# A change to a kernel

A Trainium2 kernel in raw Bass. Each change is traced through the code before it is run; then its result is given, and at the end why.

## The inputs

From the reference program:

~~~python
kernel_name = 'mk_conv_attn_hybrid_d2_conv_nchw384_bd3b13'
~~~

The reference program's inputs, by name, type and shape:

~~~text
x: float32 [8, 384, 32, 32]
L0_conv_norm_w: float32 [384]
L0_conv_in_proj_w: float32 [768, 384]
L0_conv_conv1d_w: float32 [384, 4]
L0_conv_conv1d_b: float32 [384]
L0_conv_x_proj_w: float32 [56, 384]
L0_conv_dt_proj_w: float32 [384, 24]
L0_conv_dt_proj_b: float32 [384]
L0_conv_A_log: float32 [384, 16]
L0_conv_D_param: float32 [384]
L0_conv_out_proj_w: float32 [384, 384]
L0_conv_scale_mod: float32 [1]
L0_conv_dw_w: float32 [384, 3, 3]
L0_conv_dw_b: float32 [384]
L0_conv_res_scale: float32 [1]
L1_attn_Wq: float32 [384, 384]
L1_attn_bq: float32 [384]
L1_attn_Wk: float32 [384, 384]
L1_attn_bk: float32 [384]
L1_attn_Wv: float32 [384, 384]
L1_attn_bv: float32 [384]
L1_attn_Wo: float32 [384, 384]
L1_attn_bo: float32 [384]
L1_ffn_c_fc_1: float32 [1536, 32]
L1_ffn_c_fc_2: float32 [1, 12]
L1_ffn_c_proj_1: float32 [32, 1536]
L1_ffn_c_proj_2: float32 [12, 1]
~~~

## The kernel

This version passes the check below. Parts that the changes do not touch are left out, as marked.

~~~python
from contextlib import ExitStack
import concourse.bass as bass
from concourse import mybir
F32 = mybir.dt.float32
BF16 = mybir.dt.bfloat16
ALU = mybir.AluOpType
ACT = mybir.ActivationFunctionType
AX = mybir.AxisListType.X
NB, C, HH, WW = 8, 384, 32, 32
L = HH * WW
KT = C // 128
HALF = L // 2
NS = 16
NTAP = 4
RANK = 24
NH, DH = 6, 64
QT = L // 128
FF = 1536
NF = FF // 128
KI = 32
WP = WW + 2
UP = L + 2 * (NTAP - 1)
ROWS = 2 * NS * KT
DROWS = NS * KT
VK = KT - 1
NG2 = 2 * NS
# ... lines 27 to 33 stand in the diff
NV = V_A + NS
GROUPS = []
for _h in range(0, NH, 2):
    for _g in (_h, _h + 1):
# ... lines 38 to 42 left out
NG = len(GROUPS)
NPJ = 20
FGRP = 3
NFG = NF // FGRP
# ... lines 47 to 82 left out
def hybrid_block(nc, x, chan, scal, k128, k32, w_in, w_x, w_dt, w_out, wq, wk, wv, wo, fc1, fc2, pr1, pr2, kept, bc_rows, out):
    with ExitStack() as ctx:
        def sb(name, shape, dt=F32):
            return ctx.enter_context(nc.sbuf_tensor(name, shape, dt))
        def sem(name):
            return ctx.enter_context(nc.semaphore(name))
# ... lines 89 to 112 left out
        zs = sb("zs", [128, KT, L])
        hb = [sb(f"hb{i}", [128, L]) for i in range(NHB)]
# ... lines 115 to 120 left out
        early = c_row[0][:, 0:256]
        xa = sb("xa", [128, KT, L])
# ... lines 123 to 128 left out
        xr_a, xr_b, xr_rest = pt[:, 0:HALF].bitcast(BF16), pt[:, HALF:L].bitcast(BF16), prob
# ... lines 130 to 144 left out
        lnx_of = [xn1, xn2]
# ... lines 146 to 152 left out
        pB = ctx.enter_context(nc.psum_tensor("pB", [128, 4, HALF], F32))
        pBC = [pB[:, 2 * i:2 * i + 2, :].rearrange("p b t -> p (b t)") for i in range(2)]
        pW = ctx.enter_context(nc.psum_tensor("pW", [128, 4, HALF], F32))
# ... lines 156 to 160 left out
        first_in, eps_set = sem("first_in"), sem("eps_set")
        consts_in, prep_act, prep_dve, prep_pe, prep_pool, fc_split = (
            sem(n) for n in ("consts_in", "prep_act", "prep_dve", "prep_pe", "prep_pool", "fc_split"))
        kept_set, xn_in, win_in, out_dma, kept_in = (
            sem(n) for n in ("kept_set", "xn_in", "win_in", "out_dma", "kept_in"))
        kept_add = [sem(f"kept_add{k}") for k in range(KT)]
        pad_zero, sq_ready, ms_ready, ms_log, rstd_ready, xn_ready, ip_ready, ip_evac = (
            sem(n) for n in ("pad_zero", "sq_ready", "ms_ready", "ms_log", "rstd_ready", "xn_ready", "ip_ready",
                             "ip_evac"))
        dw_step, tap_ready, tap_added, sig_ready, loc_ready, cd_ready, cv_ready, uc_ready, uc1_raw, uc1_ready, zs_ready = (
            sem(n) for n in ("dw_step", "tap_ready", "tap_added", "sig_ready", "loc_ready", "cd_ready", "cv_ready",
                             "uc_ready", "uc1_raw", "uc1_ready", "zs_ready"))
        xd_ready, xd_evac, yd_ready = (sem(n) for n in ("xd_ready", "xd_evac", "yd_ready"))
        dt_ready, sum_ready, sp_abs, sp_exp, sp_ready, delta_ready, du_ready = (
            sem(n) for n in ("dt_ready", "sum_ready", "sp_abs", "sp_exp", "sp_ready", "delta_ready", "du_ready"))
        skip_added = sem("skip_added")
# ... lines 177 to 182 stand in the diff
        q_in, k_in, v_in, op_in, o_in = (sem(n) for n in ("q_in", "k_in", "v_in", "op_in", "o_in"))
        pad_e, pad_o, qp_ready = (sem(n) for n in ("pad_e", "pad_o", "qp_ready"))
        yz_ready, op_ready, xa_ready = (sem(n) for n in ("yz_ready", "op_ready", "xa_ready"))
        ln_mean, ln_xc, ln_sq, ln_var, ln_log, ln_rs, ln_xn = (
            sem(n) for n in ("ln_mean", "ln_xc", "ln_sq", "ln_var", "ln_log", "ln_rs", "ln_xn"))
        pj_ready, pj_evac, s_ready, nmax_ready, p_ready, tr_ready, pt_ready, pv_done, rinv_ready, ctx_ready = (
# ... lines 189 to 194 stand in the diff
                             "x2_ready"))
        LOG_EXP = "natural_log_exp_and_others"
        def at(per, b, n):
            v = b * per + n
            return max(v, 0) if isinstance(v, int) else v
        def alone(b):
            return isinstance(b, int) and b == NB
        def scores_bank(b, n):
            return pBC[0] if alone(b) and n % 2 else pS
        def prob_bank(b, half):
            return pBC[1][:, half * HALF:(half + 1) * HALF] if alone(b) else pW[:, 2 + half, :]
        def halves(b, g):
            return (0, 1) if alone(b) or g % 2 == 0 else (1, 0)
# ... lines 208 to 214 stand in the diff
            return min(b + 2, NB) if isinstance(b, int) else b + 2
        def evacs(b):
            return 12 * NB if isinstance(b, int) and b >= NB - 1 else at(12, b + 1, 6)
        def ring(b):
            return 4 if alone(b) else 2
        def proj_bank(b, n):
            return pW[:, (n + 2) % 4 if alone(b) else n % 2, :]
        def proj_tile(n):
            return (n % KT, n // KT) if n < 6 else ((n - 14) // 2, n % 2)
        def wo_bank(n):
            return pW[:, n % 2 if n < 4 else n - 2, :]
        def prepares(b):
            return not (isinstance(b, int) and b >= NB - 1)
        def latest(b):
            return min(b, NB - 1) if isinstance(b, int) else b
# ... lines 230 to 237 left out
        def landed(r):
            return 16 * (r // KT + 1)
# ... lines 240 to 245 left out
        def _(sp):
# ... lines 247 to 278 left out
            def beside_rows(kind, n, b, more):
# ... lines 280 to 290 left out
                elif (kind, n) == ("scores", LAST[NH - 2] + 2):
                    sp.wait_ge(s_ready, at(NG, a, LAST[NH - 2] + 1))
                    load_weight(o_w, wo, o_in)
                elif (kind, n) == ("ctx_t", 0) and not alone(b) and not more:
                    sp.wait_ge(s_ready, at(NG, a, NG))
                    load_weight(k_w, wk, k_in)
                elif (kind, n) == ("ctx_t", 5) and more:
                    sp.wait_ge(ct_evac, at(6, a, 6))
                    sp.dma_start(ip_w, w_in.rearrange("(k p) e -> p k e", p=128)).then_inc(win_in, 16)
                elif (kind, n) == ("wo", 5) and not alone(b) and not more:
                    sp.wait_ge(wo_ready, at(6, a, 6))
                    load_weight(v_w, wv, v_in)
# ... lines 303 to 308 stand in the diff
            def iteration(b, layer0, layer1, more):
                if layer0:
                    sp.dma_start(kept[b], x[b]).then_inc(kept_set, 16)
# ... lines 312 to 314 left out
                    for g in range(2, NG2 + 2):
# ... lines 316 to 322 left out
                        if g == NS + 2 and more and not layer1:
                            sp.wait_ge(m1_done, at(ROWS, b, DROWS))
                            load_next(b + 1)
                        for r in range(KT * (g - 2), KT * (g - 1)):
                            for kind, n in beside(r, layer1, more):
                                beside_rows(kind, n, b, more)
                    sp.wait_ge(da_ready, at(ROWS, b, ROWS))
# ... lines 330 to 332 left out
                    if not more:
                        sp.wait_ge(op_ready, at(6, b, 6))
                        load_weight(q_w, wq, q_in)
                else:
                    for kind, n in ALONE:
# ... lines 338 to 344 stand in the diff
            sp.wait_ge(kept_in, 16 * NB)
            sp.wait_ge(q_in, 16 * NB)
            sp.wait_ge(k_in, 16 * NB)
            sp.wait_ge(v_in, 16 * NB)
            sp.wait_ge(op_in, 16 * NB)
            sp.wait_ge(o_in, 16 * NB)
        NFIRST, NCONST = 16 * 7, 16 * 8
        @block.tensor
        def _(pe):
# ... lines 354 to 362 left out
            def project(bank, w, cols, src, toks, done):
                for k in range(KT):
                    mm = pe.matmul(bank, w[:, k, cols], src[:, k, toks], start=(k == 0), stop=(k == KT - 1))
                mm.then_inc(done, 1)
            def in_project(b, lo, hi):
                for t in range(lo, hi):
# ... lines 369 to 379 left out
                    for k in range(KT):
                        mm = pe.matmul(bank, ip_w[:, k, 128 * m:128 * m + 128],
# ... lines 382 to 384 left out
            def causal(b, d, lo, hi):
                pe.wait_ge(cd_ready, (3 if b == 0 else 3 * b) if isinstance(b, int) else at(3, b, 0))
                for i in range(lo, hi):
# ... lines 388 to 400 left out
                    for j in range(NTAP):
                        off = (j if d == 0 else 2 * (NTAP - 1) - j) + c * HALF
                        mm = pe.matmul(pW[:, 2 + i % 2 if d else (i + 3) % 4, :], cd[m][:, 128 * j:128 * j + 128],
                                       up[:, m, off:off + HALF], start=(j == 0), stop=(j == NTAP - 1))
                    mm.then_inc(cv_ready, 1)
            def steps_in(b, d):
# ... lines 407 to 410 left out
                for c in range(2):
                    for k in range(KT):
                        mm = pe.matmul(pW[0:56, 2 * d + c, :], xp_w[:, k, :], uc[d][:, k, c * HALF:(c + 1) * HALF],
                                       start=(k == 0), stop=(k == KT - 1))
                mm.then_inc(xd_ready, 1)
            def out_project(b, lo, hi):
                for t in range(lo, hi):
                    m, c = t % KT, t // KT
                    if t == 0:
                        pe.wait_ge(yz_ready, at(3, b, 3))
                        pe.wait_ge(op_in, at(16, b, 16))
                        pe.wait_ge(x2_ready, at(2, b, 0))
                    if t < 4 and not (isinstance(b, int) and b == NB - 1):
                        pe.wait_ge(delta_ready, at(6, b + 1, 1 + t // 2))
                    elif t >= 4:
                        pe.wait_ge(xa_ready, at(6, b, t - 3))
                    project(out_bank(t), op_w, slice(128 * m, 128 * m + 128), zs,
                            slice(c * HALF, (c + 1) * HALF), op_ready)
            def average(bank, src, toks, done):
                for k in range(KT):
                    mm = pe.matmul(bank, ones_c, src[:, k, toks], start=(k == 0), stop=(k == KT - 1))
                mm.then_inc(done, 1)
            def step_size(b, d, k):
# ... lines 434 to 441 left out
                for c in range(2):
                    mm = pe.matmul(dt_bank[g][:, c * HALF:(c + 1) * HALF], dt_w[d][:, 128 * k:128 * k + 128],
                                   dtr[d][:, c * HALF:(c + 1) * HALF], start=True, stop=True)
                mm.then_inc(dt_ready, 1)
            def scores(b, n):
# ... lines 447 to 449 left out
                if alone(b):
                    pe.wait_ge(m2_done, at(ROWS, a, ROWS))
                    if n >= 2:
                        pe.wait_ge(p_ready, at(NG, a, n - 1))
                elif n:
                    pe.wait_ge(p_ready, at(NG, a, n))
                for h, i, c0 in GROUPS[n]:
# ... lines 457 to 464 left out
                    mm = pe.matmul(bank[:, end - 128:end], ident_bf[:, :], causal_bf[:, :], start=False, stop=True)
                mm.then_inc(s_ready, 1)
            def transpose_prob(b, g):
                a = b - 1
                pe.wait_ge(p_ready, at(NG, a, g + 1))
                for n, half in enumerate(halves(b, g)):
                    if g:
                        pe.wait_ge(pt_ready, at(2 * NG, a, 2 * g))
                    if g and n and not alone(b):
                        pe.wait_ge(ctx_ready, at(NG, a, g))
                    for j in range(4):
# ... lines 476 to 481 stand in the diff
                    causal(b, 1, n, n + 1)
                elif kind == "step_x":
                    steps_in(b, 1)
# ... lines 485 to 497 stand in the diff
                        average(pW[:, c, :], sq_of[n], slice(c * HALF, (c + 1) * HALF), ln_var)
                elif kind == "proj":
                    if n == 0:
# ... lines 501 to 505 left out
                    pe.wait_ge(ln_xn, at(2, a, 1 if n < (KT if alone(b) else 1) else 2))
# ... lines 507 to 513 left out
                    else:
                        j = n - 6
                        for k in range(KT):
                            mm = pe.matmul(bank[:, 0:C], xn1[:, k, 128 * j:128 * j + 128], v_w[:, k, :],
                                           start=(k == 0), stop=(k == KT - 1))
                        mm.then_inc(pj_ready, 1)
# ... lines 520 to 530 left out
                elif kind == "values":
                    if n:
                        g = n - 1
                        if alone(b):
                            pe.wait_ge(ctx_ready, at(NG, a, g))
                        for m, half in enumerate(halves(b, g)):
                            pe.wait_ge(pt_ready, at(2 * NG, a, 2 * g + 1 + m))
                            part = [(t, h, j, c0 + 128 * j) for t, (h, i, c0) in enumerate(GROUPS[g])
                                    for j in range(i + 1) if (c0 + 128 * j) // HALF == half]
                            for q, (t, h, j, col) in enumerate(part):
                                mm = pe.matmul(value_bank(b, g)[:, DH * t:DH * t + DH], pt[:, col:col + 128],
                                               vtok[:, j, DH * h:DH * h + DH], start=(m == 0 and q == 0),
                                               stop=(m == 1 and q == len(part) - 1))
                        mm.then_inc(pv_done, 1)
                elif kind == "ctx_t":
                    m, c = n % KT, n // KT
                    pe.wait_ge(ctx_ready, at(NG, a, NG))
                    if n >= 4:
                        pe.wait_ge(ct_evac, at(6, a, n - 3))
                    for j in range(4):
                        mm = pe.transpose(pW[:, (n + 2) % 4, 128 * j:128 * j + 128],
                                          ctxk[:, 4 * c + j, 128 * m:128 * m + 128], ident)
# ... lines 553 to 558 stand in the diff
                    if n in (2, 3):
                        pe.wait_ge(wo_add, at(6, a, n - 1))
                    elif n >= 4 and prepares(b):
                        pe.wait_ge(ms_log, at(1, b + 1, 1))
                    project(wo_bank(n), o_w, slice(128 * m, 128 * m + 128), ctxT,
                            slice(c * HALF, (c + 1) * HALF), wo_ready)
                elif kind == "mlp_in":
                    for c in range(2):
                        pe.wait_ge(ln_xc, at(4, a, 3 + c))
                        if prepares(b):
                            pe.wait_ge(ip_evac, at(12, b + 1, 1 + c))
                        for k in range(KT):
                            mm = pe.matmul(pW[:, 2 + c, :], kin_w[:, k, :],
                                           xn2[:, k, c * HALF:(c + 1) * HALF], start=(k == 0), stop=(k == KT - 1))
                        mm.then_inc(xr_ready, 1)
                elif kind == "mlp":
                    c, q = n // (NFG + 1), n % (NFG + 1)
                    g = c * NFG + q
# ... lines 577 to 590 stand in the diff
                            pe.wait_ge(x2_ready, at(2, a, c))
                        for f in range(FGRP):
                            ft = FGRP * q + f
                            pe.matmul(bank[:, f, :], fc_bf[:, 128 * ft:128 * ft + 128], xr_a[:, toks],
                                      start=True, stop=False)
                            mm = pe.matmul(bank[:, f, :], fc_bf[0:2 * KI, 128 * ft:128 * ft + 128],
                                           xr_b[0:2 * KI, toks], start=False, stop=True)
                        mm.then_inc(fc_ready, 1)
                    if not alone(b):
                        if q < NFG:
# ... lines 601 to 603 left out
                    if q >= 1:
                        pe.wait_ge(h_ready, at(2 * NFG, a, g))
                        if q == 1 and c:
                            pe.wait_ge(r_evac, at(2, a, c))
                        for f in range(FGRP):
                            ft = FGRP * (q - 1) + f
                            mm = pe.matmul(pW[0:KI, 3, :], pr_w[:, ft, :], hid[:, (g - 1) % 2, f, :],
                                           start=(ft == 0), stop=(ft == NF - 1))
                        mm.then_inc(r_done, 1)
                elif kind == "mlp_out":
                    toks = slice(n * HALF, (n + 1) * HALF)
                    for m in range(KT):
                        pe.matmul(pW[:, m, :], ident, xa[:, m, toks], start=True, stop=False)
# ... lines 617 to 623 stand in the diff
                    pe.wait_ge(xd_evac, at(4, b + 1, 0))
                    pe.wait_ge(sq_ready, at(3, b + 1, 3))
                    for c in range(2):
                        average(pW[:, 2 + c, :], xsq, slice(c * HALF, (c + 1) * HALF), ms_ready)
                elif kind == "next_in":
                    if n in (2, 3):
                        pe.wait_ge(xr_raw, at(2, b - 1, n - 1))
                    in_project(b + 1, n, n + 1)
            def iteration(b, layer0, layer1, more):
                if layer0:
# ... lines 634 to 645 left out
                    if layer1:
                        out_project(b - 1, 0, 6)
                    in_project(b, 6, 12)
                    for r, d, n, k in rows():
# ... lines 650 to 656 stand in the diff
            samples(pe, iteration)
        @block.scalar
        def _(act):
            def prepare():
# ... lines 661 to 664 left out
                act.copy(ident_bf[:, :], ident)
                act.copy(causal_bf[:, :], early[:, 0:128]).then_inc(prep_act, 1)
            def narrow_copies(b, d):
                act.wait_ge(xd_ready, at(2, b, d + 1))
                bank = pT if d else pS
                act.copy(bc_raw[d], bank[0:32, :]).then_inc(xd_evac, 1)
                act.copy(dtr[d][0:RANK, :], bank[32:56, :]).then_inc(xd_evac, 1)
            def soft_abs(b, d, k):
                if d == 0:
                    act.wait_ge(delta_ready, at(6, b, 0))
                    act.wait_ge(y_in[(2, 0, 1)[k]], at(YIN, b, 0))
                elif k:
                    act.wait_ge(sum_ready, at(3, b, k))
                else:
                    act.wait_ge(kept_add[2], at(16, b, 16))
                act.wait_ge(dt_ready, at(6, b, 3 * d + k + 1))
                act.activation(soft[d][k][:, :], dt_bank[KT * d + k][:, :], ACT.Abs).then_inc(sp_abs, 1)
# ... lines 682 to 722 left out
            def gates(b, lo, hi):
                for k in BRANCH[lo:hi]:
                    if k < VK:
                        act.wait_ge(dw_step, at(9 * VK, b, 9 * (k + 1)))
                    else:
                        act.wait_ge(tap_added, at(8, b, 8))
                    act.activation(taps[k], taps[k], ACT.Sigmoid).then_inc(sig_ready, 1)
# ... lines 730 to 776 left out
            def item(kind, n, b, early):
# ... lines 778 to 797 left out
                elif kind == "step_copy" and not early:
                    act.wait_ge(du_ready, at(6, b, 4 + n))
                    act.wait_ge(xa_ready, at(6, b, 0))
                    act.copy(delta[1][:, n, :], dt_bank[KT + n][:, :]).then_inc(delta_ready, 1)
                elif kind == "ln_var" and early:
                    for c in range(2):
                        if n == 0:
                            act.wait_ge(du_ready, at(6, latest(b), 3))
                        else:
                            act.wait_ge(m1_done, at(ROWS, latest(b), DROWS))
                        act.wait_ge(ln_xc, at(4, a, 2 * n + c + 1))
# ... lines 809 to 814 stand in the diff
                        act.activation(bank, bank, ACT.Ln, bias=eps5).then_inc(ln_log, inc)
                        act.wait_ge(ln_log, at(4, a, 2 * n + c))
                        act.activation(bank, bank, ACT.Exp, scale=-0.5).then_inc(ln_rs, inc)
                elif (kind, n) == ("proj", 17) and early:
                    pad_query(b, 0)
                elif kind == "proj" and not early:
                    act.wait_ge(pj_ready, at(NPJ, a, n + 1))
                    act.wait_ge(ln_var, at(4, a, 2))
                    if n >= 14 and n % 2 == 0 and not alone(b):
                        act.wait_ge(skip_added, at(KT, b, skips_to(n // 2 - 7)))
                    bank = proj_bank(b, n)
                    if n < 6 or n >= 14:
                        m, c = proj_tile(n)
                        toks = slice(c * HALF, (c + 1) * HALF)
# ... lines 829 to 835 left out
                elif kind == "scores" and early:
                    if n == 0:
                        act.wait_ge(bc_out[0], at(16, latest(b), 16))
                        act.wait_ge(bc_out[1], at(16, latest(b), 16))
# ... lines 840 to 844 left out
                elif kind == "values" and early:
                    if n:
                        g = n - 1
                        for m, half in enumerate(halves(b, g)):
                            act.wait_ge(tr_ready, at(2 * NG, a, 2 * g + m + 1))
                            if g:
                                act.wait_ge(pv_done, at(NG, a, g))
                            act.copy(pt[:, half * HALF:(half + 1) * HALF], prob_bank(b, half)).then_inc(pt_ready, 1)
                    if n < NG:
                        act.wait_ge(nmax_ready, at(NG, a, n + 1))
                        if n:
                            act.wait_ge(tr_ready, at(2 * NG, a, 2 * n))
                        if n >= 2:
                            act.wait_ge(ctx_ready, at(NG, a, n - 1))
# ... lines 859 to 866 left out
                elif kind == "values" and not early and n == NG:
                    scale_ctx(b, NG - 1)
                elif kind == "ctx_t" and not early:
                    m, c = n % KT, n // KT
# ... lines 871 to 886 stand in the diff
                    c, q = n // (NFG + 1), n % (NFG + 1)
                    g = c * NFG + q
                    if q < NFG:
                        act.wait_ge(fc_ready, at(2 * NFG, a, g + 1))
                        if g >= 2:
                            act.wait_ge(r_done, at(2 * NFG, a, g - 1))
                        act.activation(hid[:, g % 2, :, :], hidden_bank(b, g)[:, 0:FGRP, :], ACT.Gelu).then_inc(h_ready, 1)
                        if not alone(b):
                            act.preload_act_table_set(LOG_EXP)
                    else:
# ... lines 897 to 904 stand in the diff
                    act.wait_ge(pv_done, at(NG, b, 0))
                    for k in range(KT):
                        act.activation(xsq[:, k, :], xnext[:, k, :], ACT.Square).then_inc(sq_ready, 1)
                elif kind == "next_rstd" and not early:
                    act.wait_ge(ms_ready, at(2, b + 1, 2))
                    act.wait_ge(tr_ready, at(2 * NG, b, 0))
# ... lines 911 to 915 left out
            def iteration(b, layer0, layer1, more):
                if layer0:
                    if isinstance(b, int) and b == 0:
                        act.preload_act_table_set(LOG_EXP)
# ... lines 920 to 923 left out
                            copy_u(0, t)
                        act.wait_ge(prep_dve, 2)
                    for i in range(6):
# ... lines 927 to 940 stand in the diff
                        act.wait_ge(fc_split, 5)
                    for k in range(2):
                        skip(b, 0, k)
                    for r, d, n, k in rows():
                        for kind, i in beside(r, layer1, more):
                            item(kind, i, b, True)
                        if r + 1 < ROWS:
                            decay(b, r + 1)
                        for kind, i in beside(r, layer1, more):
# ... lines 950 to 957 left out
        def _(dve):
# ... lines 959 to 961 left out
            def split_hidden():
# ... lines 963 to 965 left out
                dve.tensor_tensor(fc_raw, fc_raw, fc_bf[:, :], ALU.subtract).then_inc(fc_split, 1)
# ... lines 967 to 1000 left out
            def times_u1(b, k):
                dve.wait_ge(sum_ready, at(3, b, k + 1))
                dve.wait_ge(yd_ready, at(6, b, 6))
                dve.tensor_tensor(du[1][:, k, :], dt_bank[KT + k][:, :], uc[1][:, k, :], ALU.mult).then_inc(du_ready, 1)
            def times_u(b, k):
                dve.wait_ge(delta_ready, at(6, b, k + 1))
                dve.wait_ge(m1_done, at(ROWS, b, 0))
                dve.tensor_tensor(du[0][:, k, :], delta[0][:, k, :], uc[0][:, k, :], ALU.mult).then_inc(du_ready, 1)
            def depthwise(b, k):
                for j in range(9):
# ... lines 1011 to 1014 left out
                    if j == 0:
                        dve.wait_ge(xn_ready, at(3, b, 3))
                        dve.wait_ge(m2_done, at(ROWS, b, k - 1))
                        dve.tensor_scalar(acc, win, w, vec[:, k, V_DWB:V_DWB + 1], ALU.mult, ALU.add)\
                           .then_inc(dw_step, 1)
                    else:
                        dve.wait_ge(dw_step, at(9 * VK, b, step))
                        dve.scalar_tensor_tensor(out=acc, in0=win, scalar=w, in1=acc, op0=ALU.mult,
                                                 op1=ALU.add).then_inc(dw_step, 1)
            def local(b, k):
                dve.wait_ge(sig_ready, at(KT, b, BRANCH.index(k) + 1))
                for i in range(KT):
                    dve.wait_ge(y_in[i], at(YIN, b, 0))
                dve.scalar_tensor_tensor(out=gate[k].rearrange("p (h w) -> p h w", w=WW),
                                         in0=taps[k].rearrange("p (h w) -> p h w", w=WW), scalar=rs_col,
# ... lines 1030 to 1039 stand in the diff
                dve.wait_ge(op_ready, at(6, b, t + 1))
                dve.wait_ge(kept_in, at(16, b, 16))
                dve.wait_ge(out_dma, at(16, b, 0))
                dve.scalar_tensor_tensor(out=xa[:, m, toks], in0=out_bank(t), scalar=g_col,
                                         in1=xres[:, m, toks], op0=ALU.mult, op1=ALU.add).then_inc(xa_ready, 1)
            def scan_row(b, r, n, k, d):
                dve.wait_ge(da_ready, at(ROWS, b, r + 1))
                dve.wait_ge(m1_done, at(ROWS, b, r + 1))
                buf = pBC[r % 2][:, :]
                dve.tensor_tensor_scan(flow(d, buf), flow(d, buf), flow(d, hb[r % NHB][:, :]), 0.0,
                                       ALU.mult, ALU.add).then_inc(scan_done, 1)
            def output_row(b, r, n, k, d):
                g = NS * d + n
                if k == 0:
                    dve.wait_ge(c_in[g % 2], at(16 * NS, b, 16 * (g // 2 + 1)))
# ... lines 1055 to 1060 stand in the diff
                    finish(a, n)
                elif kind == "step_sum" and not early:
# ... lines 1063 to 1078 stand in the diff
                        dve.wait_ge(ln_rs, at(4, a, 2 * n + c + 1))
                        dve.tensor_tensor(lnx_of[n][:, :, toks], lnx_of[n][:, :, toks],
                                          pW[:, c:c + 1, :].broadcast_to([128, KT, HALF]), ALU.mult)\
                           .then_inc(ln_xn, 1)
                elif kind == "values" and early and n < NG:
                    dve.wait_ge(s_ready, at(NG, a, n + 1))
                    if n >= 2:
                        dve.wait_ge(p_ready, at(NG, a, n - 1))
# ... lines 1087 to 1091 left out
                elif (kind == "scores" and early == (n not in CROWDED) and n >= 2
                      or kind == "values" and not early and n == NG):
                    g = n - 2 if kind == "scores" else n - 1
                    st, nt = 2 * (g % 2), len(GROUPS[g])
                    dve.wait_ge(p_ready, at(NG, a, g + 1))
                    if g >= 2:
                        dve.wait_ge(ctx_ready, at(NG, a, g - 1))
                    dve.reciprocal(stat[:, 2, st:st + nt], stat[:, 1, st:st + nt]).then_inc(rinv_ready, 1)
# ... lines 1100 to 1118 stand in the diff
                       .then_inc(xr_step, 1)
                elif kind == "next_norm" and not early:
                    dve.wait_ge(wo_ready, at(6, b, 0))
# ... lines 1122 to 1127 left out
                    for k in range(KT):
                        dve.scalar_tensor_tensor(out=xnp[:, k, 1:1 + HH, 1:1 + WW],
# ... lines 1130 to 1132 left out
                                                 op0=ALU.mult, op1=ALU.mult).then_inc(xn_ready, 1)
            def iteration(b, layer0, layer1, more):
                if layer0:
# ... lines 1136 to 1147 left out
                    for r, d, n, k in rows():
                        for kind, i in beside(r, layer1, more):
# ... lines 1150 to 1154 left out
                            times_u(b, 2)
                        for kind, i in beside(r, layer1, more):
                            item(kind, i, b, False)
# ... lines 1158 to 1163 stand in the diff
                        item(kind, i, b, True)
                        item(kind, i, b, False)
            for b in range(NB + 1):
                iteration(b, b < NB, b > 0, b < NB - 1)
        @block.gpsimd
        def _(pool):
# ... lines 1170 to 1172 left out
            def diagonals():
                for m in range(KT):
                    pool.tensor_tensor(cd[m].rearrange("p (j e) -> p j e", j=NTAP),
                                       ident.unsqueeze(1).broadcast_to([128, NTAP, 128]),
                                       vec[:, m, V_CW:V_CW + NTAP].unsqueeze(2).broadcast_to([128, NTAP, 128]),
                                       ALU.mult).then_inc(cd_ready, 1)
# ... lines 1179 to 1200 left out
            def gated(b):
                for k in range(KT):
                    pool.wait_ge(y_in[k], at(YIN, b, YIN))
                    pool.wait_ge(zs_ready, at(3, b, k + 1))
                    pool.tensor_tensor(zs[:, k, :], y[:, k, :], zs[:, k, :], ALU.mult).then_inc(yz_ready, 1)
            def keep_local(b, k):
                pool.wait_ge(loc_ready, at(KT, b, BRANCH.index(k) + 1))
                pool.dma_start(kept[b][128 * k:128 * k + 128, :], gate[k], accum_op=ALU.add).then_inc(kept_add[k], 16)
            def input_row(b, r):
# ... lines 1210 to 1217 left out
                if r >= NHB:
                    pool.wait_ge(y_in[(r - NHB) % KT], at(YIN, b, landed(r - NHB)))
                pool.tensor_tensor(hb[r % NHB][:, :], du[d][:, k, :], b_row[g % 2][:, :], ALU.mult)\
                    .then_inc(m1_done, 1)
            def sum_row(b, r):
                k = r % KT
                pool.wait_ge(m2_done, at(ROWS, b, r + 1))
                if r == SKIP[k]:
                    pool.wait_ge(yd_ready, at(6, b, KT + skips_to(k)))
                    pool.tensor_tensor(hb[r % NHB][:, :], hb[r % NHB][:, :], skip_row[k], ALU.add).then_inc(skip_added, 1)
                    pool.wait_ge(skip_added, at(KT, b, skips_to(k)))
                if r < KT:
                    pool.wait_ge(yd_ready, at(6, b, 3))
# ... lines 1231 to 1236 stand in the diff
                    if layer1:
                        gated(b - 1)
                    pool.wait_ge(kept_set, at(16, b, 16))
                    for r in range(ROWS):
                        for kind, i in beside(r, layer1, more):
                            item(kind, i, b, more)
# ... lines 1243 to 1252 stand in the diff
            for b in range(NB + 1):
                iteration(b, b < NB, b > 0, b < NB - 1)
def constants():
# ... lines 1256 to 1261 left out
    k32 = np.zeros((KI, 2 * C), np.float32)
# ... lines 1263 to 1273 left out
    at = {n[8:]: np.asarray(v) for n, v in inputs.items() if n.startswith("L1_attn_")}
# ... lines 1275 to 1305 left out
~~~

## The check

Each version is built for the chip and then run in the instruction-level simulator with its race detector on. The run must end, and the outputs must be finite and agree with the reference within bounds. A version can fail by a data race, a semaphore race, a deadlock, NaN or inf, wrong values, a read of memory that it has not written, or a refusal by the build. The simulator fills memory that was never written with NaN and refuses most reads of bytes that still belong to an earlier tile.

## Change 1, to the kernel above

~~~diff
--- before.py
+++ after.py
@@ -27,7 +27,7 @@
 NHB = 5
 YIN = 16 * 2 * NS
 LAG = 2
-TAPS = (0, 3, 4, 6, 7, 8, 8)
+TAPS = (0, 3, 3, 4, 5, 6, 6)
 BRANCH = (0, 2, 1)
 (V_NW, V_CB, V_DTB, V_D, V_DWB, V_BQ, V_BK, V_BV, V_BO) = range(9)
 V_CW, V_DW, V_A = 9, 13, 22
@@ -177,6 +177,7 @@
         da_ready, m1_done, scan_done, m2_done = (
             sem(n) for n in ("da_ready", "m1_done", "scan_done", "m2_done"))
         y_in = [sem(f"y_in{k}") for k in range(KT)]
+        y_added = [sem(f"y_added{k}") for k in range(KT)]
         bc_out = [sem(f"bc_out{d}") for d in range(2)]
         b_in = [sem(f"b_in{i}") for i in range(2)]
         c_in = [sem(f"c_in{i}") for i in range(2)]
@@ -189,6 +190,7 @@
             sem(n) for n in ("pj_ready", "pj_evac", "s_ready", "nmax_ready", "p_ready", "tr_ready", "pt_ready",
                              "pv_done", "rinv_ready", "ctx_ready"))
         ct_ready, ct_evac, wo_ready, wo_add = (sem(n) for n in ("ct_ready", "ct_evac", "wo_ready", "wo_add"))
+        fo_part, x2_part = sem("fo_part"), sem("x2_part")
         xr_raw, xr_scaled = sem("xr_raw"), sem("xr_scaled")
         xr_ready, xr_step, fc_ready, h_ready, r_done, r_evac, fo_ready, x2_ready = (
             sem(n) for n in ("xr_ready", "xr_step", "fc_ready", "h_ready", "r_done", "r_evac", "fo_ready",
@@ -208,7 +210,7 @@
         def value_bank(b, g):
             return pW[:, 3 if alone(b) else 2 + g % 2, :]
         def hidden_bank(b, g):
-            return pB if alone(b) and (g + g // NFG) % 2 else pW
+            return pB if alone(b) and g % 2 == 0 else pW
         def out_bank(t):
             return pW[:, (t + 2) % 4, :]
         def norms(b):
@@ -303,6 +305,14 @@
                 elif (kind, n) == ("scores", 16) and more:
                     sp.wait_ge(m1_done, at(ROWS, b, DROWS))
                     load_next(b + 1)
+                elif (kind, n) == ("mlp_add", 0) and alone(b):
+                    sp.wait_ge(x2_ready, at(2, a, 1))
+                    sp.dma_start(out[a].rearrange("(k p) t -> p k t", p=128)[:, :, 0:HALF], xa[:, :, 0:HALF])\
+                      .then_inc(out_dma, 16)
+                elif (kind, n) == ("mlp_add", 1) and alone(b):
+                    for m in range(KT):
+                        sp.wait_ge(x2_part, m + 1)
+                        sp.dma_start(out[a][128 * m:128 * m + 128, HALF:L], xa[:, m, HALF:L]).then_inc(out_dma, 16)
                 elif (kind, n) == ("mlp_add", 1):
                     sp.wait_ge(x2_ready, at(2, a, 2))
                     sp.dma_start(out[a].rearrange("(k p) t -> p k t", p=128), xa[:, :, :]).then_inc(out_dma, 16)
@@ -338,7 +348,7 @@
                         beside_rows(kind, n, b, more)
             for b in range(NB + 1):
                 iteration(b, b < NB, b > 0, b < NB - 1)
-            sp.wait_ge(out_dma, 16 * NB)
+            sp.wait_ge(out_dma, 16 * (NB + KT))
             sp.wait_ge(win_in, 16 * (NB - 1))
             sp.wait_ge(xn_in, 16 * NB)
             sp.wait_ge(kept_set, 16 * NB)
@@ -476,6 +486,13 @@
                         mm = pe.transpose(prob_bank(b, half)[:, 128 * j:128 * j + 128],
                                           prob[:, half * HALF + 128 * j:half * HALF + 128 * j + 128], ident)
                     mm.then_inc(tr_ready, 1)
+            def mean(a, n, c):
+                if n == 0:
+                    pe.wait_ge(xa_ready, at(6, a, 3 * c + 3))
+                    pe.wait_ge(ip_evac, at(12, latest(a + 1), 12))
+                else:
+                    pe.wait_ge(wo_add, at(6, a, 3 * c + 3))
+                average(pW[:, c, :], xa, slice(c * HALF, (c + 1) * HALF), ln_mean)
             def item(kind, n, b):
                 a = b - 1
                 if kind == "conv":
@@ -485,13 +502,8 @@
                 elif kind == "step_in":
                     step_size(b, 1, n)
                 elif kind == "ln_mean":
-                    for c in range(2):
-                        if n == 0:
-                            pe.wait_ge(xa_ready, at(6, a, 3 * c + 3))
-                            pe.wait_ge(ip_evac, at(12, latest(b), 12))
-                        else:
-                            pe.wait_ge(wo_add, at(6, a, 3 * c + 3))
-                        average(pW[:, c, :], xa, slice(c * HALF, (c + 1) * HALF), ln_mean)
+                    for c in range(1 if alone(b) else 0, 2):
+                        mean(a, n, c)
                 elif kind == "ln_var":
                     for c in range(2):
                         pe.wait_ge(ln_sq, at(4, a, 2 * n + c + 1))
@@ -553,6 +565,8 @@
                     mm.then_inc(ct_ready, 1)
                 elif kind == "wo":
                     m, c = n % KT, n // KT
+                    if n == 5 and alone(b):
+                        mean(a, 1, 0)
                     if n == 0:
                         pe.wait_ge(o_in, at(16, a, 16))
                     pe.wait_ge(ct_evac, at(6, a, 6 if n >= 2 else n + 3))
@@ -577,14 +591,16 @@
                     def hidden(g):
                         c, q, bank = g // NFG, g % NFG, hidden_bank(b, g)
                         toks = slice(c * HALF, (c + 1) * HALF)
-                        pe.wait_ge(xr_step, at(5, a, 5))
+                        pe.wait_ge(xr_step, at(5, a, 10 if alone(b) and c else 5))
                         if g == 0:
                             pe.wait_ge(ip_evac, evacs(b))
                         if alone(b):
                             pe.wait_ge(p_ready, at(NG, a, NG))
                             pe.wait_ge(pt_ready, at(2 * NG, a, 2 * NG))
+                            if g == 1:
+                                pe.wait_ge(xr_scaled, at(2, a, 2))
                             if g >= 2:
-                                pe.wait_ge(h_ready, at(2 * NFG, a, g if g == NFG else g - 1))
+                                pe.wait_ge(h_ready, at(2 * NFG, a, g - 1))
                         elif g:
                             pe.wait_ge(h_ready, at(2 * NFG, a, g))
                         if q == (1 if alone(b) else 0) and c:
@@ -617,7 +633,10 @@
                     pe.wait_ge(r_evac, at(2, a, n + 1))
                     for m in range(KT):
                         mm = pe.matmul(pW[:, m, :], kout_w[:, 128 * m:128 * m + 128], rr[:, toks], start=False, stop=True)
-                    mm.then_inc(fo_ready, 1)
+                        if alone(b) and n:
+                            mm.then_inc(fo_part, 1)
+                    if not (alone(b) and n):
+                        mm.then_inc(fo_ready, 1)
                 elif kind == "next_mean":
                     pe.wait_ge(ct_evac, at(6, b - 1, 6))
                     pe.wait_ge(delta_ready, at(6, b + 1, 0))
@@ -650,7 +669,9 @@
                         for kind, i in beside(r, layer1, more):
                             item(kind, i, b)
                     if not more:
-                        out_project(b, 0, 6)
+                        out_project(b, 0, 5)
+                        mean(b, 0, 0)
+                        out_project(b, 5, 6)
                 else:
                     for kind, i in ALONE:
                         item(kind, i, b)
@@ -809,6 +830,8 @@
                         toks = slice(c * HALF, (c + 1) * HALF)
                         act.activation(sq_of[n][:, :, toks], lnx_of[n][:, :, toks], ACT.Square).then_inc(ln_sq, 1)
                 elif kind == "ln_rs" and not early:
+                    if alone(b):
+                        act.preload_act_table_set(LOG_EXP)
                     for bank, c in [(pW[:, 0, :], 1), (pW[:, 1, :], 2)] if alone(b) else [(pS, 2)]:
                         inc = 1 if alone(b) else 2
                         act.wait_ge(ln_var, at(4, a, 2 * n + c))
@@ -871,16 +894,26 @@
                     act.wait_ge(ct_ready, at(6, a, n + 1))
                     act.activation(ctxT[:, m, c * HALF:(c + 1) * HALF], pW[:, (n + 2) % 4, :], ACT.Identity,
                                    bias=vec[:, m, V_BV:V_BV + 1]).then_inc(ct_evac, 1)
+                elif kind == "mlp_raw" and not early and alone(b):
+                    act.wait_ge(pv_done, at(NG, a, NG))
+                    for c in range(2):
+                        toks = slice(c * HALF, (c + 1) * HALF)
+                        act.wait_ge(xr_ready, at(2, a, c + 1))
+                        act.copy(xr_rest[:, toks], pW[:, 2 + c, :]).then_inc(xr_raw, 1)
+                        act.wait_ge(xr_scaled, at(2, a, c + 1))
+                        act.copy(xr_a[:, toks], xr_rest[:, toks]).then_inc(xr_step, 1)
+                        act.wait_ge(xr_step, at(5, a, 5 * c + 2))
+                        act.copy(xr_b[:, toks], xr_rest[:, toks]).then_inc(xr_step, 1)
                 elif kind == "mlp_raw" and not early:
                     act.wait_ge(pv_done, at(NG, a, NG))
                     act.wait_ge(xn_ready, at(3, norms(b), 0))
                     for c in range(2):
                         act.wait_ge(xr_ready, at(2, a, c + 1))
                         act.copy(xr_rest[:, c * HALF:(c + 1) * HALF], pW[:, 2 + c, :]).then_inc(xr_raw, 1)
-                elif kind == "mlp_cast" and early:
+                elif kind == "mlp_cast" and early and not alone(b):
                     act.wait_ge(xr_scaled, at(2, a, 2))
                     act.copy(xr_a, xr_rest[:, :]).then_inc(xr_step, 1)
-                elif kind == "mlp_low" and early:
+                elif kind == "mlp_low" and early and not alone(b):
                     act.wait_ge(xr_step, at(5, a, 2))
                     act.copy(xr_b, xr_rest[:, :]).then_inc(xr_step, 1)
                 elif kind == "gelu" and not early or kind == "mlp" and n % (NFG + 1) == NFG and not early:
@@ -897,8 +930,13 @@
                         act.wait_ge(r_done, at(2 * NFG, a, g))
                         act.copy(rr[:, c * HALF:(c + 1) * HALF], pW[0:KI, 3, :]).then_inc(r_evac, 1)
                 elif kind == "mlp_add" and not early:
-                    act.wait_ge(fo_ready, at(2, a, n + 1))
-                    act.copy(xa[:, :, n * HALF:(n + 1) * HALF], pW[:, 0:3, :]).then_inc(x2_ready, 1)
+                    if alone(b) and n:
+                        for m in range(KT):
+                            act.wait_ge(fo_part, m + 1)
+                            act.copy(xa[:, m, HALF:L], pW[:, m, :]).then_inc(x2_part, 1)
+                    else:
+                        act.wait_ge(fo_ready, at(2, a, n + 1))
+                        act.copy(xa[:, :, n * HALF:(n + 1) * HALF], pW[:, 0:3, :]).then_inc(x2_ready, 1)
                 elif kind == "next_square" and early:
                     act.wait_ge(xn_in, at(16, b + 1, 16))
                     act.wait_ge(du_ready, at(6, b, 3) if not isinstance(b, int) or b >= 0 else 0)
@@ -927,14 +965,17 @@
                         tap_row_of(b, TAPS[i], TAPS[i + 1])
                         silu_u(b, i)
                     tap_row_of(b, TAPS[6], 9)
-                    gates(b, 0, 2)
+                    gates(b, 0, 1)
                     narrow_copies(b, 0)
+                    gates(b, 1, 2)
+                    soft_abs(b, 0, 0)
                     gates(b, 2, 3)
                     act.preload_act_table_set(LOG_EXP)
                     for k in range(KT):
                         if k == 2:
                             decay(b, 0)
-                        soft_abs(b, 0, k)
+                        if k:
+                            soft_abs(b, 0, k)
                         soft_exp(b, 0, k)
                         soft_log(b, 0, k)
                     if isinstance(b, int) and b == 0:
@@ -1030,10 +1071,13 @@
                                          in1=xnp[:, k, 1:1 + HH, 1:1 + WW], op0=ALU.mult, op1=ALU.mult)\
                    .then_inc(loc_ready, 1)
             def last_gated(b):
-                for k in range(KT):
-                    dve.wait_ge(y_in[k], at(YIN, b, YIN))
-                    dve.wait_ge(zs_ready, at(3, b, k + 1))
-                    dve.tensor_tensor(zs[:, k, :], y[:, k, :], zs[:, k, :], ALU.mult).then_inc(yz_ready, 1)
+                k, r = KT - 1, ROWS - 1
+                dve.wait_ge(m2_done, at(ROWS, b, ROWS))
+                dve.wait_ge(y_in[k], at(YIN, b, landed(r) - 16))
+                dve.tensor_tensor(y[:, k, :], y[:, k, :], hb[r % NHB][:, :], ALU.add).then_inc(y_added[k], 1)
+                dve.wait_ge(y_added[k], 1)
+                dve.wait_ge(zs_ready, at(3, b, k + 1))
+                dve.tensor_tensor(zs[:, k, :], y[:, k, :], zs[:, k, :], ALU.mult).then_inc(yz_ready, 1)
             def finish(b, t):
                 m, c = t % KT, t // KT
                 toks = slice(c * HALF, (c + 1) * HALF)
@@ -1055,6 +1099,15 @@
                 dve.wait_ge(scan_done, at(ROWS, b, r + 1))
                 dve.tensor_tensor(hb[r % NHB][:, :], pBC[r % 2][:, :], c_row[g % 2][:, :], ALU.mult)\
                    .then_inc(m2_done, 1)
+            def centre(b, n, c):
+                toks = slice(c * HALF, (c + 1) * HALF)
+                if n == 0:
+                    dve.wait_ge(ip_ready, at(12, latest(b), 12))
+                else:
+                    dve.wait_ge(xn_ready, at(3, norms(b), 0))
+                dve.wait_ge(ln_mean, at(4, b - 1, 2 * n + c + 1))
+                dve.tensor_tensor(lnx_of[n][:, :, toks], xa[:, :, toks],
+                                  pW[:, c:c + 1, :].broadcast_to([128, KT, HALF]), ALU.subtract).then_inc(ln_xc, 1)
             def item(kind, n, b, early):
                 a = b - 1
                 if kind == "finish" and not early:
@@ -1063,16 +1116,8 @@
                     soft_sum(b, 1, n)
                     times_u1(b, n)
                 elif kind == "ln_xc" and not early:
-                    for c in range(2):
-                        toks = slice(c * HALF, (c + 1) * HALF)
-                        if n == 0:
-                            dve.wait_ge(ip_ready, at(12, latest(b), 12))
-                        else:
-                            dve.wait_ge(xn_ready, at(3, norms(b), 0))
-                        dve.wait_ge(ln_mean, at(4, a, 2 * n + c + 1))
-                        dve.tensor_tensor(lnx_of[n][:, :, toks], xa[:, :, toks],
-                                          pW[:, c:c + 1, :].broadcast_to([128, KT, HALF]),
-                                          ALU.subtract).then_inc(ln_xc, 1)
+                    for c in range(1 if alone(b) else 0, 2):
+                        centre(b, n, c)
                 elif kind == "ln_apply" and not early:
                     for c in range(2):
                         toks = slice(c * HALF, (c + 1) * HALF)
@@ -1100,19 +1145,34 @@
                 elif kind == "wo_add" and not early:
                     t, m, c = n, n % KT, n // KT
                     toks = slice(c * HALF, (c + 1) * HALF)
+                    if n == 5 and alone(b):
+                        centre(b, 1, 0)
                     dve.wait_ge(wo_ready, at(6, a, t + 1))
                     dve.scalar_tensor_tensor(out=xa[:, m, toks], in0=wo_bank(t), scalar=vec[:, m, V_BO:V_BO + 1],
                                              in1=xa[:, m, toks], op0=ALU.add, op1=ALU.add).then_inc(wo_add, 1)
+                elif kind == "mlp_scale" and early and alone(b):
+                    for c in range(2):
+                        toks = slice(c * HALF, (c + 1) * HALF)
+                        dve.wait_ge(ln_rs, at(4, a, 3 + c))
+                        dve.wait_ge(xr_raw, at(2, a, c + 1))
+                        dve.tensor_tensor(xr_rest[:, toks], xr_rest[:, toks], pW[:, c, :], ALU.mult).then_inc(xr_scaled, 1)
+                        dve.wait_ge(xr_step, at(5, a, 5 * c + 1))
+                        dve.tensor_tensor(xr_rest[:, toks], xr_rest[:, toks], xr_a[:, toks], ALU.subtract)\
+                           .then_inc(xr_step, 1)
+                        dve.wait_ge(xr_step, at(5, a, 5 * c + 3))
+                        dve.tensor_copy(xr_a[3 * KI:4 * KI, toks], xr_b[3 * KI:4 * KI, toks]).then_inc(xr_step, 1)
+                        dve.tensor_tensor(xr_b[0:KI, toks], xr_rest[0:KI, toks], xr_b[0:KI, toks], ALU.subtract)\
+                           .then_inc(xr_step, 1)
                 elif kind == "mlp_scale" and early:
                     for c in range(2):
                         part = xr_rest[:, c * HALF:(c + 1) * HALF]
                         dve.wait_ge(ln_rs, at(4, a, 3 + c))
                         dve.wait_ge(xr_raw, at(2, a, c + 1))
                         dve.tensor_tensor(part, part, pW[:, c, :], ALU.mult).then_inc(xr_scaled, 1)
-                elif kind == "mlp_split" and not early:
+                elif kind == "mlp_split" and not early and not alone(b):
                     dve.wait_ge(xr_step, at(5, a, 1))
                     dve.tensor_tensor(xr_rest[:, :], xr_rest[:, :], xr_a, ALU.subtract).then_inc(xr_step, 1)
-                elif kind == "mlp_fix" and not early:
+                elif kind == "mlp_fix" and not early and not alone(b):
                     dve.wait_ge(xr_step, at(5, a, 3))
                     dve.tensor_copy(xr_a[3 * KI:4 * KI, :], xr_b[3 * KI:4 * KI, :]).then_inc(xr_step, 1)
                     dve.tensor_tensor(xr_b[0:KI, :], xr_rest[0:KI, :], xr_b[0:KI, :], ALU.subtract)\
@@ -1158,6 +1218,8 @@
                     if not more:
                         last_gated(b)
                         for t in range(6):
+                            if t == 5:
+                                centre(b + 1, 0, 0)
                             finish(b, t)
                 else:
                     for kind, i in ALONE:
@@ -1231,6 +1293,14 @@
                 else:
                     pool.wait_ge(y_in[k], at(YIN, b, landed(r) - 16))
                 pool.dma_start(y[:, k, :], hb[r % NHB][:, :], accum_op=ALU.add).then_inc(y_in[k], 16)
+            def last_row(b, k):
+                r = ROWS - KT + k
+                pool.wait_ge(m2_done, at(ROWS, b, r + 1))
+                pool.wait_ge(y_in[k], at(YIN, b, landed(r) - 16))
+                pool.tensor_tensor(y[:, k, :], y[:, k, :], hb[r % NHB][:, :], ALU.add).then_inc(y_added[k], 1)
+                pool.wait_ge(y_added[k], 1)
+                pool.wait_ge(zs_ready, at(3, b, k + 1))
+                pool.tensor_tensor(zs[:, k, :], y[:, k, :], zs[:, k, :], ALU.mult).then_inc(yz_ready, 1)
             def iteration(b, layer0, layer1, more):
                 if layer0:
                     depthwise(b)
@@ -1243,10 +1313,14 @@
                         input_row(b, r)
                         if r < KT:
                             keep_local(b, (1, 0, 2)[r])
-                        if r >= LAG:
+                        if r >= LAG and (more or r - LAG < ROWS - KT):
                             sum_row(b, r - LAG)
-                    for r in range(ROWS - LAG, ROWS):
-                        sum_row(b, r)
+                    if more:
+                        for r in range(ROWS - LAG, ROWS):
+                            sum_row(b, r)
+                    else:
+                        for k in range(KT - 1):
+                            last_row(b, k)
                 else:
                     for kind, i in ALONE:
                         item(kind, i, b, False)
~~~

### Trace

1. Hunks in order.
- TAPS boundaries move.
- Semaphores `y_added[k]`, `fo_part`, `x2_part` are new.
- `hidden_bank` becomes `g % 2 == 0` -> pB for the lone last iteration (b=8, a=7).
- SP stores the last sample as one half plus three tiles; the final count is `16 * (NB + KT)`.
- PE gets `mean`, called inside the last `out_project` and before `wo` 5.
- `hidden` waits change; `mlp_out` signals per tile.
- ACT: LOG_EXP preload, `mlp_raw` by halves with casts, `mlp_add` by tile, gates and `soft_abs` reordered.
- DVE: `last_gated` handles only k=2; `centre`; `mlp_scale` by halves with the split.
- Pool: `last_row` for k=0,1; the last three `sum_row` calls go.

2. TAPS. The loop covers 0-3, 3-3, 3-4, 4-5, 5-6, 6-6, then `tap_row_of(b, TAPS[6], 9)` covers 6-9. All nine rows occur once, in order. An empty call at i=1 issues nothing visible.

3. Gates. Old order: branches 0, 2, then narrow copies, then 1. New: 0, copies, 2, `soft_abs(b,0,0)`, 1. Could the early Abs overwrite something that sigmoid 1 still needs? Abs writes `soft[0][0]`; the gate works on `taps[1]`. DVE `local` reads `taps[k]` after `sig_ready` with no printed order against Abs even before the change, so the two had to be disjoint already. Abs waits `dt_ready` 6b+1; the PE needs the `dtr` copy, which now precedes it. `step_size`'s own waits are left out. By the Trainium skill's ScalarE page, abs is in every table set, so running before the preload is sound.

4. Last rows. ROWS=96, LAG=2. With `more` false, the sum runs while r-2 < 93: r=94 sums row 92, r=95 sums none. `last_row` takes 93 and 94 (hb 3 and 4), `last_gated` takes 95 (hb 0). Each waits `landed(r) - 16` = 512-16 = 496 above 512*7, the 31 accumulating DMAs of its k, so no accumulate is in flight on `y[:, k]`. `m2_done` reaches r+1 before hb is read. Row 95's input write waited for row 90, landed 16*31. The local add is followed by a wait on `y_added[k]` >= 1, a separate semaphore per k, raised once in the kernel.

5. Does anything still wait for the missing 16 of `y_in`? Printed waits at `at(YIN, b, 0)` have b at most 7 in layer0; `gated(b - 1)` needs sample 6 at most; SP's final list has no `y_in`. `SKIP[k]` could lie in rows 93-95; its value is left out, but `proj` beside the rows waits on `skip_added`, placing the skip earlier. `yz_ready` gets two from Pool and one from DVE; the only printed wait, 3b+3, needs all of them.

6. First mean. `out_bank` gives banks 2,3,0,1,2,3. `mean(7,0,0)` writes bank 0, last used by t=2, and waits `xa_ready` 42+3. DVE finishes t=0..4, then `centre(8,0,0)` waits `ln_mean` 28+1, then finishes t=5. PE mean needs only finishes 0-2, so there is no cycle. PE t=5 writes bank 3 and waits `xa_ready` 42+2. The lone `ln_mean` item then issues c=1 alone: the count is 30. `centre` writes xn1 while t=5 reads zs; zs is its own printed allocation, xn1's is left out.

7. Second mean. At `wo` 5, PE issues `mean(7,1,0)` after `wo` 4; it waits `wo_add` 42+3, freeing bank 0 (`wo_bank(2)`=0). DVE runs `centre` before `wo_add` 5 and waits `ln_mean` 31. `wo` 5 comes right after on PE, with no dependence on the centre. Does `mlp_in` c=0 hit bank 2 early? It waits `ln_xc` 31, raised after `wo_add` 4 on the FIFO DVE, and `wo_bank(4)`=2. For c=1, bank 3 is `wo` 5's, and `ln_xc` 32 follows `wo_add` 5. Closed. Whether xn2 shares bytes with `ctxT`, read by `wo` 5, is left out.

8. Hidden banks. g=0,2,4,6 pB; 1,3,5,7 pW. g reuses the bank of g-2, and `h_ready` >= g-1 says gelu g-2 is complete: g=2 needs 1, g=4 needs 3, g=7 needs 6. g=0 in pB follows the probabilities; `p_ready` NG and `pt_ready` 2NG cover it. g=1 writes pW banks 0-2, where ln_rs and the first `mlp_in` half stand; `xr_scaled` 2 implies both multiplies and both raw copies are finished. g=5 in pW waits `x2_ready` a*2+1, the read of the first `mlp_out`. The first `mlp_out` follows q=4's `h_ready` 4, so gelu 3 has released pW.

9. `xr_step` over base 35. c=0: ACT 1, DVE 2, ACT 3, DVE 4 and 5. ACT's 6 must wait for `xr_scaled` 2, whose multiply stands behind DVE's 4 and 5 on its FIFO. So 5 cannot be met by a c=1 increment. c=1: 6, 7, 8, 9, 10 against waits 5c+1=6, 5c+2=7, 5c+3=8. Hidden g>=4 waits 10. PE reads only `toks` of its half, so the two halves do not overlap.

10. Could ACT stall? `mlp_raw` now waits `xr_scaled`, which needs `ln_rs` 31 and 32 from ACT itself. If `mlp_raw` stood ahead of `ln_rs` for n=1 in ALONE, ACT would block for ever. ALONE is left out. The diff gives no sign of that order, so the point stays open rather than a finding. Within the block: raw c=0, DVE scale c=0, cast, subtract, low, fix, then c=1; each wait has its increment ahead. `pv_done` NG protects prob and pt.

11. Stores. `mlp_out` 1: `fo_part` m+1 fires after bank m's stop matmul; the identity matmuls reading xa stand earlier on PE, which completes in order. ACT copies bank m to `xa[:, m, HALF:L]`, SP stores it at `x2_part` m+1. The first half is stored after `x2_ready` 15 and not written again. `out_dma`: 7 + 1 + 3 = 11 DMAs = NB + KT. No printed wait needs `x2_ready` 16.

12. Weighing. No printed line yields a fault. The riskiest new accesses are hidden g=1 into pW banks 0-2, closed by `pe.wait_ge(xr_scaled, at(2, a, 2))`, and the early `centre`. The residue is the unseen order of ALONE (deadlock) and unseen aliases of xn1 and xn2 (data race). The forecast is a pass.

Verdict before the run: it passes the check (chance of passing: 77 in 100).

### Result

The version passed the check. It also gave the right result on a Trainium2 chip.

## Why change 1 passed

A near version failed with a data race:

~~~text
PsumBankConflict: PSUM bank conflict (core 0): PE WRITE(pW) and the earlier DVE READ(pW) both use PSUM bank 5, partitions 0-31, and nothing orders them: the earlier instruction is DVE instruction #2675 and engine PE is only synchronized with DVE instructions through #2674.
Prior Instruction I-15934 : DVE TensorTensor wait:S[xr_raw]>=16 out=[dt.float32@prob_set+512:[[1024, 128], [1, 512]]] in=[dt.float32@prob_set+512:[[1024, 128], [1, 512]], dt.float32@pW_set+512:[[2048, 128], [1, 512]]] op=AluOpType.mult  update:S[xr_scaled]++1
[cut]
~~~

From that version to this one:

~~~diff
--- before.py
+++ after.py
@@ -211,5 +211,5 @@
             return pW[:, 3 if alone(b) else 2 + g % 2, :]
         def hidden_bank(b, g):
-            return pB if alone(b) and (g + g // NFG) % 2 else pW
+            return pB if alone(b) and g % 2 == 0 else pW
         def out_bank(t):
             return pW[:, (t + 2) % 4, :]
@@ -598,6 +598,8 @@
                             pe.wait_ge(p_ready, at(NG, a, NG))
                             pe.wait_ge(pt_ready, at(2 * NG, a, 2 * NG))
+                            if g == 1:
+                                pe.wait_ge(xr_scaled, at(2, a, 2))
                             if g >= 2:
-                                pe.wait_ge(h_ready, at(2 * NFG, a, g if g == NFG else g - 1))
+                                pe.wait_ge(h_ready, at(2 * NFG, a, g - 1))
                         elif g:
                             pe.wait_ge(h_ready, at(2 * NFG, a, g))
~~~

The tightest place is the lone MLP's first use of pW. `mlp_scale` now splits each half as soon as it is scaled, so `xr_step` 5·7+5 = 40 is raised before DVE multiplies half 1 by `pW[:, 1, :]`.

In the near version `(g + g // NFG) % 2` put g = 0 in pW. Its wait on 40 covered DVE only through #2674. The message's #2675 waits `xr_raw>=16` and reads `pW_set+512`, which is pW's second bank: the half-1 multiply. PE's write there had no order against it.

Here `g % 2 == 0` sends g = 0 to pB, where `p_ready` and `pt_ready` cover the earlier use. g = 1 goes to pW behind `pe.wait_ge(xr_scaled, at(2, a, 2))`, which is 16: both multiplies. Each multiply waited for its `xr_raw` copy, so the copy of bank 2 is over too.

The strict alternation makes g-2 the previous hidden group in the same banks, so `h_ready` at g-1 suffices between hidden groups, for g = 4 also. The first `mlp_out` uses pW between g = 3 and g = 5, and the `x2_ready` wait covers that.

Before the change g = 0 stood in pW safely: `mlp_fix` raised `xr_step` 40 only after both multiplies on DVE. The deciding rule, that two engines on one bank and quadrant need an order, is in the Trainium skill's PSUM page and in the message.

The trace in hindsight. The forecast was right. Step 8 decided it: it put g = 1 in pW banks 0-2 and closed the access with `xr_scaled`, and step 12 named it, with the early `centre`, among the riskiest new accesses. Step 9 showed that DVE's 4 and 5 of half 0 precede the half-1 multiply, which is why `xr_step` alone would not protect pW.

Step 10 left the order of ALONE open, and steps 6 and 7 the aliases of xn1, xn2 and `ctxT`. Step 3 took disjointness of `soft[0][0]` and the taps from the earlier code, and step 5 left `SKIP` out. The pass settles in the simulator that no deadlock or race arises from these, and the chip run gave the right result.

To carry over. When whole-row work is split into halves, recheck what the old completion count implied about later reads of a PSUM bank. A count raised after half 0 does not cover half 1's read, so another engine that writes the bank next needs a wait that covers that read, or another bank.
